# A change to a kernel

A Trainium2 kernel in Tile. Each change is traced through the code before it is run; then its result is given, and at the end why.

## The inputs

From the reference program:

~~~python
kernel_name = 'mk_decoder_postln_d2_seqx_r4_c6d460'
~~~

The reference program's inputs, by name, type and shape:

~~~text
x: float32 [4, 512, 512]
ctx_1024: float32 [4, 512, 256]
L0_attn_q_w: float32 [512, 512]
L0_attn_q_b: float32 [512]
L0_attn_k_w: float32 [512, 512]
L0_attn_k_b: float32 [512]
L0_attn_v_w: float32 [512, 512]
L0_attn_v_b: float32 [512]
L0_attn_o_w: float32 [512, 512]
L0_attn_o_b: float32 [512]
L0_xattn_in_proj_w: float32 [512, 256]
L0_xattn_conv_w: float32 [512, 1, 4]
L0_xattn_conv_b: float32 [512]
L0_xattn_x_proj_w: float32 [48, 512]
L0_xattn_dt_proj_w: float32 [512, 16]
L0_xattn_dt_proj_b: float32 [512]
L0_xattn_A_log: float32 [512, 16]
L0_xattn_D: float32 [512]
L0_ffn_w_fc: float32 [1280, 512]
L0_ffn_w_proj: float32 [512, 1280]
L1_attn_weight_qkv: float32 [768, 512]
L1_attn_weight_proj: float32 [512, 512]
L1_xattn_Wq: float32 [512, 2048]
L1_xattn_Wk: float32 [256, 2048]
L1_xattn_Wv: float32 [256, 2048]
L1_xattn_Wo: float32 [2048, 512]
L1_xattn_gq: float32 [128]
L1_xattn_gk: float32 [128]
L1_ffn_lut: float32 [16]
L1_ffn_gate_idx: int32 [1376, 512]
L1_ffn_up_idx: int32 [1376, 512]
L1_ffn_down_idx: int32 [512, 1376]
~~~

## The kernel

This version passes the check below.

~~~python
from collections import deque
from contextlib import ExitStack
import numpy as np
import concourse.bass as bass
import concourse.tile as tile
from concourse import mybir
from concourse.masks import make_identity
from concourse._compat import with_exitstack
F32 = mybir.dt.float32
F32R = mybir.dt.float32r
I32 = mybir.dt.int32
AF = mybir.ActivationFunctionType
ALU = mybir.AluOpType
AX = mybir.AxisListType
NB = 4
T = 512
D = 512
SP_QUADS = (
    (-2.321687378756357, 0.43240706918640565),
    (-1.4247363777333693, 2.702104908211726),
    (-0.0822521082478041, 3.2574703000495675),
    (1.0093577039499766, 1.1060629067889431),
)
SP_LEAD = 0.005232681294100975
FILL = dict(pre=(1, 1, 1, 1), mid=(2, 2, 1, 1), qkv=(1, 1, 0, 0), out=((1, 1), (1, 1), (0, 0), (0, 0)), rms=(1, 1, 0, 0))
F1_IN = (None, None, 0, 1)
LUT_AT = 2
MAGIC = 1597463040.0
SQ128 = 11.313708498984761
@with_exitstack
def decoder_kernel(ctx: ExitStack, tc: tile.TileContext, a: dict, out: bass.AP):
    nc = tc.nc
    V, S, G, PE, DM = nc.vector, nc.scalar, nc.gpsimd, nc.tensor, nc.sync
    def pool(name, bufs, **kw):
        return ctx.enter_context(tc.tile_pool(name=name, bufs=bufs, **kw))
    cpool = pool("c", 1)
    psa = pool("psa", 1, space=bass.MemoryType.PSUM)
    psm = pool("psm", 4, space=bass.MemoryType.PSUM)
    dram = pool("dr", 1, space=bass.MemoryType.DRAM)
    sb = pool("sb", 2)
    def mm_ps():
        return psm.tile([128, 512], F32, tag="mm", name="mmps")
    def tile2(tag, bufs, dt=F32, shape=(128, 512)):
        return sb.tile(list(shape), dt, tag=tag, name=tag, bufs=bufs)
    def tmp():
        return tile2("tmp", 5)
    ident = cpool.tile([128, 128], F32, name="ident")
    make_identity(nc, ident[:])
    ones32 = cpool.tile([128, 32], F32, name="ones32")
    V.memset(ones32[:], 1.0 / 128)
    onesN = cpool.tile([128, 128], F32, name="onesN")
    V.memset(onesN[:], 1.0)
    ones2 = cpool.tile([128, 128], F32R, name="ones2")
    V.tensor_copy(ones2[:], onesN[:])
    mask32 = cpool.tile([128, 128], F32, name="mask32")
    V.memset(mask32[:], 0.0)
    mask4 = cpool.tile([128, 4], F32, name="mask4")
    V.memset(mask4[:], 0.0)
    for j in range(4):
        V.memset(mask32[32 * j:32 * j + 32, 32 * j:32 * j + 32], 1.0)
        V.memset(mask4[32 * j:32 * j + 32, j:j + 1], 1.0)
    def cload(name, shape):
        t = cpool.tile(list(shape), F32, name="c_" + name)
        DM.dma_start(t[:], a[name])
        return t
    conv_w = cload("conv_w", (128, 4, 4))
    conv_b = cload("conv_b", (128, 4))
    dtb = cload("dt_b", (128, 4))
    Dp = cload("Dp", (128, 4))
    V.tensor_scalar(Dp[:], Dp[:], 0.5, None, ALU.mult)
    Aneg = cload("A_log", (128, 64))
    S.activation(Aneg[:], Aneg[:], AF.Exp)
    V.tensor_scalar(Aneg[:], Aneg[:], -1.0, None, ALU.mult)
    xpw = cload("x_projT", (128, 4, 128))
    bq = cload("q_b", (128, 4))
    xsc = cpool.tile([128, 1], F32, name="xsc")
    V.memset(xsc[:], 0.5)
    V.tensor_reduce(xsc[0:32, :], ident[0:32, 16:32], AX.X, ALU.add)
    V.tensor_scalar(xsc[0:32, :], xsc[0:32, :], -0.25, 0.5, ALU.mult, ALU.add)
    nbq = cpool.tile([128, 4], F32, name="nbq")
    V.tensor_scalar(nbq[:], bq[:], -1.0, None, ALU.mult)
    spc = cpool.tile([128, 4], F32, name="spc")
    for i, (qa, _) in enumerate(SP_QUADS):
        V.memset(spc[:, i:i + 1], qa)
    browt = cpool.tile([66, 512], F32R, name="browt")
    dtw = cload("dt_projT", (128, 128))
    brow = {}
    dA = []
    NDA = 2
    for i in range(NDA):
        t = cpool.tile([128, 2, 512], F32, name=f"dA{i}")
        G.memset(t[:, :, 0:1], 0.0)
        dA.append(t)
    dA_i = [0]
    gqk = cpool.tile([128, 1], F32, name="gqk")
    nguard = cpool.tile([128, 1], F32, name="nguard")
    lutb = cpool.tile([128, 16], F32, name="lutb")
    lutd = cpool.tile([128, 8], F32, name="lutd")
    def consts_brow():
        for bi, nm in enumerate(("k_b", "v_b", "o_b")):
            p0 = 32 * bi
            r0 = tmp()
            hi, lo = tile2("hh", 3, F32R), tile2("hl", 3, F32R)
            DM.dma_start(r0[0:1, :], a[nm])
            V.tensor_copy(hi[0:1, :], r0[0:1, :])
            V.tensor_tensor(lo[0:1, :], r0[0:1, :], hi[0:1, :], ALU.subtract)
            DM.dma_start(browt[p0:p0 + 1, :].bitcast(F32), hi[0:1, :].bitcast(F32))
            DM.dma_start(browt[p0 + 1:p0 + 2, :].bitcast(F32), lo[0:1, :].bitcast(F32))
            brow[nm] = (ones2[p0:p0 + 2, :], browt[p0:p0 + 2, :])
    def consts_late():
        gq = cload("gq", (128, 1))
        gk = cload("gk", (128, 1))
        V.tensor_tensor(gqk[:], gq[:], gk[:], ALU.mult)
        DM.dma_start(lutb[:], a["lut"].broadcast_to([128, 16]))
        lv = lutb[:].rearrange("p (j two) -> p j two", two=2)
        V.tensor_tensor(lutd[:], lv[:, :, 1], lv[:, :, 0], ALU.subtract)
        grow = tmp()
        DM.dma_start(grow[:, 0:128], a["gq_row"].broadcast_to([128, 128]))
        DM.dma_start(grow[:, 128:256], a["gk_row"].broadcast_to([128, 128]))
        V.tensor_tensor(grow[:, 0:128], grow[:, 0:128], grow[:, 128:256], ALU.mult)
        V.scalar_tensor_tensor(grow[:, 128:256], grow[:, 0:128], -1.0, grow[:, 0:128], ALU.mult, ALU.max)
        V.tensor_reduce(nguard[:], grow[:, 128:256], AX.X, ALU.max)
        V.tensor_scalar(nguard[:], nguard[:], -SQ128, 60.0, ALU.mult, ALU.add)
        V.tensor_scalar(nguard[:], nguard[:], 0.0, None, ALU.min)
    def dscr(name, shape, dt=F32):
        return dram.tile(list(shape), dt, name="d_" + name, tag="d_" + name)
    NCH = dict(q_w=4, k_w=4, v_w=4, o_w=4, in_w=2, wq_a=4, wkv_a=2, wp_a=4,
               Wq=16, Wk=8, Wv=8, Wo=16, gate=10, up=10, down=10)
    wsc = {k: [dscr(f"{k}{c}", (128, 2, 512)) for c in range(n)] for k, n in NCH.items()}
    wsc["gateL"] = [dscr("gateL", (128, 2, 384))]
    wsc["upL"] = [dscr("upL", (128, 2, 384))]
    wsc["downL"] = [dscr("downL", (96, 2, 512))]
    wsc["fc"] = [dscr(f"fc{c}", (128, 512)) for c in range(10)]
    wsc["pj"] = [dscr(f"pj{c}", (128, 512)) for c in range(10)]
    wsc["ctx"] = [dscr(f"ctx{c}", (128, 2, 512)) for c in range(8)]
    x1_d = [[dscr(f"x1_{b}_{k}", (128, 512)) for k in range(4)] for b in range(NB)]
    xs_d = [[dscr(f"xs_{b}_{k}", (128, 512)) for k in range(4)] for b in range(NB)]
    xo_d = [[dscr(f"xo_{b}_{k}", (128, 512)) for k in range(4)] for b in range(NB)]
    bc_d = [dscr(f"bc{b}", (32, 512)) for b in range(NB)]
    K_d = [[dscr(f"K{b}_{h}", (128, 2, 512)) for h in range(16)] for b in range(NB)]
    V_d = [[[dscr(f"V{b}_{g}_{k}", (128, 4, 129)) for k in range(4)] for g in range(4)] for b in range(NB)]
    sk_d = [[dscr(f"sk{b}_{g}", (4, 512)) for g in range(4)] for b in range(NB)]
    sq_d = [[dscr(f"sq{b}_{g}", (4, 512)) for g in range(4)] for b in range(NB)]
    rq_d = [[dscr(f"rq{b}_{g}", (4, 512)) for g in range(4)] for b in range(NB)]
    kv_d = [[dscr(f"kv{b}_{k}", (128, 256)) for k in range(4)] for b in range(NB)]
    def split_raw(src, hi, lo, p=128):
        raw = tile2("xe", 2)
        DM.dma_start(raw[:p], src)
        S.copy(hi, raw[:p])
        G.tensor_tensor(lo, raw[:p], hi, ALU.subtract)
    have = set()
    def wload(name, c, p=128, w=512, keep=True):
        t = sb.tile([128, 2, w], F32R, tag="wst", name="wst", bufs=6)
        if (name, c) in have or name in ("gate", "up", "down", "gateL", "upL", "downL"):
            DM.dma_start(t[:p].bitcast(F32), wsc[name][c])
        else:
            split_raw(a[name][c], t[:p, 0, :], t[:p, 1, :], p)
            if keep:
                G.dma_start(wsc[name][c], t[:p].bitcast(F32))
                have.add((name, c))
        return t
    tern = {}
    def tern_stats(name):
        acc = cpool.tile([128, 10], F32, name="ta_" + name)
        for c in range(10):
            raw = tile2("rb", 2)
            DM.dma_start(raw[:], a[name][c])
            S.activation(raw[:], raw[:], AF.Abs, accum_out=acc[:, c:c + 1])
        s1 = cpool.tile([128, 1], F32, name="ts_" + name)
        V.tensor_reduce(s1[:], acc[:], AX.X, ALU.add)
        ps = mm_ps()
        PE.matmul(ps[:, 0:1], onesN[:], s1[:], start=True, stop=True)
        m = cpool.tile([128, 3], F32, name="tm_" + name)
        V.tensor_scalar(m[:, 0:1], ps[:, 0:1], 1.0 / 655360.0, 1e-5, ALU.mult, ALU.max)
        V.tensor_scalar(m[:, 1:2], m[:, 0:1], 0.7, None, ALU.mult)
        V.tensor_scalar(m[:, 2:3], m[:, 1:2], -1.0, None, ALU.mult)
        tern[name] = m
    def tern_scale():
        s = cpool.tile([128, 1], F32, name="tsc")
        mf, mp = tern["fc"], tern["pj"]
        V.tensor_tensor(s[:], mf[:, 0:1], mf[:, 0:1], ALU.mult)
        V.tensor_tensor(s[:], s[:], mp[:, 0:1], ALU.mult)
        tern["all"] = s
    def tern_prep(name):
        m = tern[name]
        for c in range(10):
            for o in (0, 256):
                q = sb.tile([128, 256], F32, tag="l_leaf", name="l_leaf", bufs=4)
                lt = sb.tile([128, 256], F32, tag="l_bit", name="l_bit", bufs=4)
                raw = q[:]
                DM.dma_start(raw, a[name][c][:, o:o + 256])
                V.tensor_scalar(lt[:], raw, m[:, 2:3], None, ALU.is_lt)
                V.scalar_tensor_tensor(q[:], raw, m[:, 1:2], lt[:], ALU.is_gt, ALU.subtract)
                G.dma_start(wsc[name][c][:, o:o + 256], q[:])
    def tern_load(name, c):
        q = tile2("pt", 4, F32R)
        DM.dma_start(q[:].bitcast(F32), wsc[name][c])
        return q
    def prep_lut(name, c, p=128, w=512):
        hw = w // 2
        for o in (0, hw):
            bits = []
            for k in range(4):
                bits.append(sb.tile([128, 256], I32, tag="l_bit", name="l_bit", bufs=4))
            idx = bits[3]
            DM.dma_start(idx[:p, :hw], a[name][c][:, o:o + hw])
            for k in range(4):
                V.tensor_scalar(bits[k][:p, :hw], idx[:p, :hw], 1 << k, None, ALU.bitwise_and)
            st = []
            for j in range(8):
                t = sb.tile([128, 256], F32, tag="l_leaf", name="l_leaf", bufs=4)
                if j % 2 == 0:
                    S.activation(t[:p, :hw], bits[0][:p, :hw], AF.Identity,
                                 scale=lutd[:p, j:j + 1], bias=lutb[:p, 2 * j:2 * j + 1])
                else:
                    G.tensor_scalar(t[:p, :hw], bits[0][:p, :hw], lutd[:p, j:j + 1],
                                    lutb[:p, 2 * j:2 * j + 1], ALU.mult, ALU.add)
                cur = (t, 0)
                while st and st[-1][1] == cur[1]:
                    lo_t, lev = st.pop()
                    V.copy_predicated(lo_t[:p, :hw], bits[lev + 1][:p, :hw], cur[0][:p, :hw])
                    cur = (lo_t, lev + 1)
                st.append(cur)
            w_t = st[0][0]
            hl = sb.tile([128, 2, 256], F32R, tag="l_hl", name="l_hl", bufs=1)
            S.copy(hl[:p, 0, :hw], w_t[:p, :hw])
            G.tensor_tensor(hl[:p, 1, :hw], w_t[:p, :hw], hl[:p, 0, :hw], ALU.subtract)
            G.dma_start(wsc[name][c][:, :, o:o + hw], hl[:p, :, :hw].bitcast(F32))
    def mm3(ps, lh, ll, rh, rl, start, stop):
        PE.matmul(ps, lh, rh, start=start, stop=False)
        PE.matmul(ps, lh, rl, start=False, stop=False)
        PE.matmul(ps, ll, rh, start=False, stop=stop)
    def rsqrt(src, w, eps, post=None):
        m = sb.tile([128, 16], F32, tag="rs_m", name="rs_m", bufs=3)
        hv = sb.tile([128, 16], F32, tag="rs_h", name="rs_h", bufs=3)
        y = sb.tile([128, 16], F32, tag="rs_y", name="rs_y", bufs=4)
        t = sb.tile([128, 16], F32, tag="rs_t", name="rs_t", bufs=3)
        it = sb.tile([128, 16], I32, tag="rs_i", name="rs_i", bufs=3)
        V.tensor_scalar(m[:, :w], src, eps, None, ALU.add)
        V.tensor_scalar(hv[:, :w], m[:, :w], -0.5, None, ALU.mult)
        V.tensor_scalar(it[:, :w], m[:, :w].bitcast(I32), 1, None, ALU.logical_shift_right)
        V.tensor_scalar(y[:, :w].bitcast(I32), it[:, :w], -1.0, MAGIC, ALU.mult, ALU.add)
        for i in range(3):
            V.tensor_tensor(t[:, :w], y[:, :w], y[:, :w], ALU.mult)
            V.tensor_tensor(t[:, :w], t[:, :w], hv[:, :w], ALU.mult)
            V.scalar_tensor_tensor(y[:, :w], t[:, :w], 1.5, y[:, :w], ALU.add, ALU.mult)
        if post is not None:
            V.tensor_scalar(y[:, :w], y[:, :w], post, None, ALU.mult)
        return y
    def ln_stats(mv, k, x):
        st = sb.tile([128, 6], F32, tag="bst", name="bst", bufs=4)
        V.bn_stats(st[:], x)
        V.bn_aggr(mv[:, k, :], st[:])
    def new_mv():
        return sb.tile([128, 4, 2], F32, tag="mv", name="mv", bufs=3)
    def ln_apply(x, mv, k, r, eng):
        if eng is V:
            V.tensor_scalar(x, x, mv[:, k, 0:1], r[:, k:k + 1], ALU.subtract, ALU.mult)
        else:
            nm = sb.tile([128, 1], F32, tag="nm", name="nm", bufs=4)
            V.scalar_tensor_tensor(nm[:], mv[:, k, 0:1], -1.0, r[:, k:k + 1], ALU.mult, ALU.mult)
            if eng is S:
                S.activation(x, x, AF.Identity, scale=r[:, k:k + 1], bias=nm[:])
            else:
                G.tensor_scalar(x, x, r[:, k:k + 1], nm[:], ALU.mult, ALU.add)
    def layernorm(xr, engs=(None, None, None, None)):
        mv = new_mv()
        for tb in range(4):
            ln_stats(mv, tb, xr[:, tb, :])
        r = rsqrt(mv[:, :, 1], 4, 1e-5)
        for tb in range(4):
            ln_apply(xr[:, tb, :], mv, tb, r, engs[tb] or V)
    def ln1(x):
        mv = new_mv()
        ln_stats(mv, 0, x)
        r = rsqrt(mv[:, 0:1, 1], 1, 1e-5)
        ln_apply(x, mv, 0, r, V)
    def new_xT():
        h = sb.tile([128, 4, 512], F32R, tag="xTh", name="xTh", bufs=1)
        l = sb.tile([128, 4, 512], F32R, tag="xTl", name="xTl", bufs=1)
        return h, l
    def transpose_split(src, h, l):
        ps = mm_ps()
        for fb in range(4):
            PE.transpose(ps[:, fb * 128:(fb + 1) * 128], src[:, fb * 128:(fb + 1) * 128], ident[:])
        pv = ps[:].rearrange("p (f t) -> p f t", f=4)
        S.copy(h, pv)
        V.tensor_tensor(l, pv, h, ALU.subtract)
    def to_xT(src):
        h, l = new_xT()
        for tb in range(4):
            ts = slice(tb * 128, tb * 128 + 128)
            transpose_split(src(tb), h[:, :, ts], l[:, :, ts])
        return h, l
    def accs():
        return [psa.tile([128, 512], F32, tag=f"acc{i}", name=f"acc{i}") for i in range(4)]
    fillers = deque()
    def fill(n=1):
        for _ in range(n):
            if fillers:
                fillers.popleft()()
    ow = []
    def load_ow():
        for kb in range(4):
            if kb < 2:
                t = tile2("kt", 2, F32R, (128, 2, 512))
                hi, lo = t[:, 0, :], t[:, 1, :]
            else:
                hi, lo = tile2("qh", 2, F32R)[:], tile2("ql", 2, F32R)[:]
            split_raw(a["o_w"][kb], hi, lo)
            ow.append((hi, lo))
    def stage_A(b):
        h, l = new_xT()
        for kb in range(4):
            raw = tmp()
            DM.dma_start(raw[:], a["xT"][b, kb])
            S.copy(h[:, kb, :], raw[:])
            G.tensor_tensor(l[:, kb, :], raw[:], h[:, kb, :], ALU.subtract)
        qp = []
        for ob in range(4):
            w = wload("q_w", ob)
            ps = mm_ps()
            for kb in range(4):
                ks = slice(kb * 128, kb * 128 + 128)
                mm3(ps[:], w[:, 0, ks], w[:, 1, ks], h[:, kb, :], l[:, kb, :], kb == 0, kb == 3)
            t, e = tile2("qg", 6), tmp()
            S.activation(e[:], ps[:], AF.Relu, scale=-1.0, bias=nbq[:, ob:ob + 1])
            S.activation(e[:], e[:], AF.Exp, scale=-1.0)
            S.activation(t[:], ps[:], AF.Relu, bias=bq[:, ob:ob + 1])
            G.tensor_tensor(t[:], t[:], e[:], ALU.add)
            qp.append(t)
            yield
        kw = [wload("k_w", kb) for kb in range(4)]
        kp = []
        for tb in range(4):
            ts = slice(tb * 128, tb * 128 + 128)
            ps = mm_ps()
            PE.matmul(ps[:], *brow["k_b"], start=True, stop=False)
            for kb in range(4):
                mm3(ps[:], h[:, kb, ts], l[:, kb, ts], kw[kb][:, 0, :], kw[kb][:, 1, :], False, kb == 3)
            t, e = tile2("pt", 4), tmp()
            S.activation(e[:], ps[:], AF.Relu, scale=-1.0)
            S.activation(e[:], e[:], AF.Exp, scale=-1.0)
            V.scalar_tensor_tensor(t[:], ps[:], 0.0, e[:], ALU.max, ALU.add)
            kp.append(t)
            yield
        vw = [wload("v_w", kb) for kb in range(4)]
        vv = []
        for tb in range(4):
            ts = slice(tb * 128, tb * 128 + 128)
            ps = mm_ps()
            PE.matmul(ps[:], *brow["v_b"], start=True, stop=False)
            for kb in range(4):
                mm3(ps[:], h[:, kb, ts], l[:, kb, ts], vw[kb][:, 0, :], vw[kb][:, 1, :], False, kb == 3)
            t = tile2("sq", 4, shape=(128, 4, 129))
            S.copy(t[:, :, 0:128], ps[:].rearrange("p (g e) -> p g e", g=4))
            G.memset(t[:, :, 128:129], 1.0)
            vv.append(t)
            yield
        kvt = tile2("vh", 2, shape=(128, 4, 132))
        kvm = [kvt[:, g, :] for g in range(4)]
        for g in range(4):
            ps = mm_ps()
            gs = slice(g * 128, g * 128 + 128)
            for tb in range(4):
                PE.matmul(ps[:, 0:129], kp[tb][:, gs], vv[tb][:, g, :], start=tb == 0, stop=tb == 3)
            t = kvm[g]
            V.tensor_tensor(t[:, 0:128], ps[:, 0:128], mask32[:], ALU.mult)
            V.tensor_scalar(t[:, 128:132], mask4[:], ps[:, 128:129], None, ALU.mult)
        yield
        prev = None
        for tb in range(5):
            nxt = None
            if tb < 4:
                ts = slice(tb * 128, tb * 128 + 128)
                at = tmp()
                for hf in range(2):
                    ps = mm_ps()
                    for g2 in range(2):
                        g = 2 * hf + g2
                        PE.matmul(ps[:, g2 * 132:g2 * 132 + 132], qp[g][:, ts], kvm[g], start=True, stop=True)
                    pv = ps[:, 0:264].rearrange("p (g e) -> p g e", g=2)
                    rz = sb.tile([128, 2, 4], F32, tag="A_rz", name="A_rz", bufs=4)
                    V.tensor_scalar(rz[:], pv[:, :, 128:132], 1e-6, None, ALU.add)
                    V.reciprocal(rz[:], rz[:])
                    V.tensor_tensor(
                        at[:, hf * 256:hf * 256 + 256].rearrange("p (g h d) -> p g h d", g=2, h=4),
                        pv[:, :, 0:128].rearrange("p g (h d) -> p g h d", h=4),
                        rz[:].unsqueeze(3).broadcast_to([128, 2, 4, 32]), ALU.mult)
                nxt = (tb, at)
            if prev is not None:
                ptb, pat = prev
                ah, al = tile2("hh", 3, F32R, (128, 4, 128)), tile2("hl", 3, F32R, (128, 4, 128))
                transpose_split(pat[:], ah[:], al[:])
                xt = tile2("on", 2)
                DM.dma_start(xt[:], a["x_tok"][b][:, ptb, :])
                ps = mm_ps()
                PE.matmul(ps[:], *brow["o_b"], start=True, stop=False)
                for kb in range(4):
                    mm3(ps[:], ah[:, kb, :], al[:, kb, :], ow[kb][0], ow[kb][1], False, kb == 3)
                V.tensor_tensor(xt[:], ps[:], xt[:], ALU.add)
                ln1(xt[:])
                DM.dma_start(x1_d[b][ptb], xt[:])
            prev = nxt
            yield
    mst = {}
    def units_MP(b):
        st = {}
        def start():
            st["u"] = sb.tile([128, 4, 512], F32, tag="M_u", name="M_u", bufs=1)
            st["dt"] = sb.tile([128, 4, 512], F32, tag="M_dt", name="M_dt", bufs=1)
            st["v"] = sb.tile([128, 4, 512], F32, tag="M_v", name="M_v", bufs=1)
            mst[b] = st
        def conv(d2):
            if d2 == 0:
                start()
            u = st["u"]
            ct = [wload("ctx", 2 * b + kb) for kb in range(2)]
            w = [wload("in_w", kb) for kb in range(2)]
            for db in (2 * d2, 2 * d2 + 1):
                dsl = slice(db * 128, db * 128 + 128)
                ps = mm_ps()
                for kb in range(2):
                    mm3(ps[:], w[kb][:, 0, dsl], w[kb][:, 1, dsl], ct[kb][:, 0, :], ct[kb][:, 1, :],
                        kb == 0, kb == 1)
                pad = tile2("rms", 1, shape=(128, 516))
                G.memset(pad[:, 0:3], 0.0)
                S.copy(pad[:, 3:515], ps[:])
                c = tmp()
                V.tensor_scalar(c[:], pad[:, 0:512], conv_w[:, db, 0:1], conv_b[:, db:db + 1], ALU.mult, ALU.add)
                for j in range(1, 4):
                    V.scalar_tensor_tensor(c[:], pad[:, j:j + 512], conv_w[:, db, j:j + 1], c[:], ALU.mult, ALU.add)
                th = tmp()
                S.activation(th[:], c[:], AF.Tanh, scale=0.5)
                V.scalar_tensor_tensor(u[:, db, :], th[:], 1.0, c[:], ALU.add, ALU.mult)
        def xproj():
            u = st["u"]
            ps = mm_ps()
            for db in range(4):
                PE.matmul(ps[:], xpw[:, db, :], u[:, db, :], start=db == 0, stop=db == 3)
            xd = tile2("M_xd", 1)
            S.activation(xd[:], ps[:], AF.Identity, scale=xsc[:])
            DM.dma_start(bc_d[b][0:16, :], xd[16:32, :])
            DM.dma_start(bc_d[b][16:32, :], xd[48:64, :])
            st["xd"] = xd
        def dtp(db):
            u, dt, v, xd = st["u"], st["dt"], st["v"], st["xd"]
            dsl = slice(db * 128, db * 128 + 128)
            ps = mm_ps()
            rs = slice(32 * db, 32 * db + 16)
            PE.matmul(ps[:], dtw[rs, :], xd[rs, :], start=True, stop=True)
            e, acc = tmp(), tmp()
            S.activation(e[:], ps[:], AF.Abs, bias=dtb[:, db:db + 1])
            S.activation(e[:], e[:], AF.Exp, scale=-1.0)
            V.tensor_scalar(dt[:, db, :], ps[:], dtb[:, db:db + 1], 0.0, ALU.add, ALU.max)
            for i, (_, qb) in enumerate(SP_QUADS):
                q = tmp()
                S.activation(q[:], e[:], AF.Square, bias=spc[:, i:i + 1])
                V.scalar_tensor_tensor(acc[:], q[:], qb, e[:] if i == 0 else acc[:], ALU.add, ALU.mult)
            V.scalar_tensor_tensor(dt[:, db, :], acc[:], SP_LEAD, dt[:, db, :], ALU.mult, ALU.add)
            G.tensor_tensor(v[:, db, :], u[:, db, :], dt[:, db, :], ALU.mult)
            G.tensor_scalar(u[:, db, :], u[:, db, :], Dp[:, db:db + 1], 0.0, ALU.mult, ALU.add)
        return [lambda: conv(0), lambda: conv(1), xproj] + [lambda db=db: dtp(db) for db in range(4)]
    def stage_M(b):
        y, dt, v = mst[b]["u"], mst[b]["dt"], mst[b]["v"]
        for n2 in range(8):
            Bt = sb.tile([128, 2, 512], F32, tag="M_BC", name="M_BC", bufs=3)
            Ct = sb.tile([128, 2, 512], F32, tag="M_BC", name="M_BC", bufs=3)
            DM.dma_start(Bt[:], bc_d[b][2 * n2:2 * n2 + 2, :].rearrange("(o n) t -> o n t", o=1).broadcast_to([128, 2, 512]))
            DM.dma_start(Ct[:], bc_d[b][16 + 2 * n2:18 + 2 * n2, :].rearrange("(o n) t -> o n t", o=1).broadcast_to([128, 2, 512]))
            for db in range(4):
                da = dA[dA_i[0] % NDA]
                dA_i[0] += 1
                for j in range(2):
                    n = 2 * n2 + j
                    S.activation(da[:, j, 1:512], dt[:, db, 1:512], AF.Exp, scale=Aneg[:, db * 16 + n:db * 16 + n + 1])
                s = sb.tile([128, 2, 512], F32, tag="M_s", name="M_s", bufs=2)
                V.tensor_tensor(s[:], v[:, db:db + 1, :].broadcast_to([128, 2, 512]), Bt[:], ALU.mult)
                sf = s[:].rearrange("p n t -> p (n t)")
                V.tensor_tensor_scan(sf, da[:].rearrange("p n t -> p (n t)"), sf, 0.0, ALU.mult, ALU.add)
                V.tensor_tensor(s[:], s[:], Ct[:], ALU.mult)
                G.tensor_tensor(y[:, db, :], s[:, 0, :], y[:, db, :], ALU.add)
                G.tensor_tensor(y[:, db, :], s[:, 1, :], y[:, db, :], ALU.add)
    def stage_G(b):
        y = mst[b]["u"]
        xr = sb.tile([128, 4, 512], F32, tag="xr", name="xr", bufs=1)
        for k in range(4):
            DM.dma_start(xr[:, k, :], x1_d[b][k])
        for db in range(4):
            sg = tmp()
            S.activation(sg[:], xr[:, db, :], AF.Tanh, scale=0.5)
            V.scalar_tensor_tensor(sg[:], sg[:], 1.0, xr[:, db, :], ALU.add, ALU.mult)
            V.scalar_tensor_tensor(y[:, db, :], sg[:], 0.5, y[:, db, :], ALU.mult, ALU.mult)
        for lb in range(4):
            ps = mm_ps()
            for db in range(4):
                PE.transpose(ps[:, db * 128:db * 128 + 128], y[:, db, lb * 128:lb * 128 + 128], ident[:])
            V.tensor_tensor(xr[:, lb, :], ps[:], xr[:, lb, :], ALU.add)
        layernorm(xr, (V, S, V, G))
        return xr
    def stage_F0(xr, side):
        h, l = to_xT(lambda tb: xr[:, tb, :])
        acc = accs()
        prev = None
        for c in range(11):
            nxt = None
            if c < 10:
                w = tern_load("fc", c)
                ps = mm_ps()
                for kb in range(4):
                    ks = slice(kb * 128, kb * 128 + 128)
                    PE.matmul(ps[:], w[:, ks], h[:, kb, :], start=kb == 0, stop=False)
                    PE.matmul(ps[:], w[:, ks], l[:, kb, :], start=False, stop=kb == 3)
                r = tmp()
                S.activation(r[:], ps[:], AF.Relu)
                hh, hl = tile2("hh", 3, F32R), tile2("hl", 3, F32R)
                S.activation(hh[:], r[:], AF.Square)
                V.scalar_tensor_tensor(r[:], ps[:], 0.0, r[:], ALU.max, ALU.mult)
                V.tensor_tensor(hl[:], r[:], hh[:], ALU.subtract)
                nxt = (hh, hl, tern_load("pj", c))
            if prev is not None:
                hh, hl, wp = prev
                for tb in range(4):
                    ts = slice(tb * 128, tb * 128 + 128)
                    PE.matmul(acc[tb][:], hh[:, ts], wp[:], start=c == 1, stop=False)
                    PE.matmul(acc[tb][:], hl[:, ts], wp[:], start=False, stop=c == 10)
            prev = nxt
            if side and c >= 2:
                side.popleft()()
        while side:
            side.popleft()()
        for tb in range(4):
            V.scalar_tensor_tensor(xr[:, tb, :], acc[tb][:], tern["all"][:], xr[:, tb, :], ALU.mult, ALU.add)
        layernorm(xr, (V, S, V, G))
    def stage_L1A_qkv(b, xr):
        h, l = to_xT(lambda tb: xr[:, tb, :])
        wq = [wload("wq_a", kb) for kb in range(4)]
        wkv = [wload("wkv_a", c) for c in range(2)]
        qs = []
        for tb in range(4):
            ts = slice(tb * 128, tb * 128 + 128)
            psq = mm_ps()
            for kb in range(4):
                mm3(psq[:], h[:, kb, ts], l[:, kb, ts], wq[kb][:, 0, :], wq[kb][:, 1, :], kb == 0, kb == 3)
            psk = mm_ps()
            for kb in range(4):
                c, o = kb // 2, (kb % 2) * 256
                mm3(psk[:, 0:256], h[:, kb, ts], l[:, kb, ts], wkv[c][:, 0, o:o + 256], wkv[c][:, 1, o:o + 256],
                    kb == 0, kb == 3)
            q = tile2("pt", 4)
            S.copy(q[:], psq[:])
            if tb % 2 == 0:
                own = tile2("rb", 2, shape=(128, 2, 256))
            S.copy(own[:, tb % 2, :], psk[:, 0:256])
            if b < NB - 1:
                S.dma_start(kv_d[b][tb], own[:, tb % 2, :])
            qs.append((q, own[:, tb % 2, :]))
        return qs
    def load_kv(b, tb):
        kvs = []
        for j in range(b):
            if (tb * b + j) % 2 == 0:
                kvl[0] = tile2("qg", 6, shape=(128, 2, 256))
            t = kvl[0][:, (tb * b + j) % 2, :]
            DM.dma_start(t, kv_d[j][tb])
            kvs.append(t)
        return kvs
    kvl = [None]
    def stage_L1A_att(b, tbs, qs):
        n, m = b + 1, len(tbs)
        kvs = [load_kv(b, tb) + [qs[tb][1]] for tb in tbs]
        sc = sb.tile([128, 2, 4, 16], F32, tag="L_sc", name="L_sc", bufs=2)
        for j in range(n):
            for i, tb in enumerate(tbs):
                pr = tile2("qh", 2)
                q4 = qs[tb][0][:].rearrange("p (k r d) -> p k r d", k=4, r=4)
                kj = kvs[i][j][:, 0:128].rearrange("p (k d) -> p k d", k=4).unsqueeze(2).broadcast_to([128, 4, 4, 32])
                V.tensor_tensor(pr[:].rearrange("p (k r d) -> p k r d", k=4, r=4), q4, kj, ALU.mult)
                V.tensor_reduce(sc[:, i, j, :], pr[:].rearrange("p (h d) -> p h d", h=16), AX.X, ALU.add)
        mx = sb.tile([128, 2, 16], F32, tag="L_mx", name="L_mx", bufs=2)
        sm = sb.tile([128, 2, 16], F32, tag="L_sm", name="L_sm", bufs=2)
        def over_j(dst, op):
            if n == 1:
                V.tensor_copy(dst[:, :m, :], sc[:, :m, 0, :])
            else:
                V.tensor_tensor(dst[:, :m, :], sc[:, :m, 0, :], sc[:, :m, 1, :], op)
                for j in range(2, n):
                    V.tensor_tensor(dst[:, :m, :], dst[:, :m, :], sc[:, :m, j, :], op)
        over_j(mx, ALU.max)
        s = sc[:, :m, :n, :]
        V.tensor_tensor(s, s, mx[:, :m, :].unsqueeze(2).broadcast_to([128, m, n, 16]), ALU.subtract)
        S.activation(s, s, AF.Exp, scale=float(1.0 / np.sqrt(32.0)))
        over_j(sm, ALU.add)
        V.reciprocal(sm[:, :m, :], sm[:, :m, :])
        V.tensor_tensor(s, s, sm[:, :m, :].unsqueeze(2).broadcast_to([128, m, n, 16]), ALU.mult)
        os_ = []
        for i in range(m):
            o = tile2("on", 2)
            for j in range(n):
                dst = o if j == 0 else tile2("qh", 2)
                pj = sc[:, i, j, :].rearrange("p (k r) -> p k r", k=4).unsqueeze(3).broadcast_to([128, 4, 4, 32])
                vj = kvs[i][j][:, 128:256].rearrange("p (k d) -> p k d", k=4).unsqueeze(2).broadcast_to([128, 4, 4, 32])
                V.tensor_tensor(dst[:].rearrange("p (k r d) -> p k r d", k=4, r=4), pj, vj, ALU.mult)
                if j > 0:
                    G.tensor_tensor(o[:], dst[:], o[:], ALU.add)
            os_.append(o)
        return os_
    def stage_L1A_out(b, tbs, os_, xr):
        ohl = []
        for o in os_:
            oh, ol = tile2("hh", 3, F32R, (128, 4, 128)), tile2("hl", 3, F32R, (128, 4, 128))
            transpose_split(o[:], oh[:], ol[:])
            ohl.append((oh, ol))
        wp = [wload("wp_a", kb) for kb in range(4)]
        for tb, (oh, ol) in zip(tbs, ohl):
            ps = mm_ps()
            for kb in range(4):
                mm3(ps[:], oh[:, kb, :], ol[:, kb, :], wp[kb][:, 0, :], wp[kb][:, 1, :], kb == 0, kb == 3)
            V.tensor_tensor(xr[:, tb, :], ps[:], xr[:, tb, :], ALU.add)
    def rms_rows(sqs, dst):
        ps = mm_ps()
        for j in range(4):
            PE.matmul(ps[32 * j:32 * j + 32, :], ones32[:], sqs[j][:], start=True, stop=True)
        t = tile2("rms", 1)
        S.copy(t[:], ps[:])
        S.dma_start(dst, t[0:128:32, :])
    def unit_KV(b, g):
        ct = [wload("ctx", 2 * b + kb) for kb in range(2)]
        wk = [wload("Wk", 2 * g + kb) for kb in range(2)]
        sqs = []
        for hd in range(4):
            hs = slice(hd * 128, hd * 128 + 128)
            ps = mm_ps()
            for kb in range(2):
                mm3(ps[:], wk[kb][:, 0, hs], wk[kb][:, 1, hs], ct[kb][:, 0, :], ct[kb][:, 1, :], kb == 0, kb == 1)
            sq = tile2("sq", 4)
            S.activation(sq[:], ps[:], AF.Square)
            sqs.append(sq)
            kt = tile2("kt", 2, F32R, (128, 2, 512))
            S.copy(kt[:, 0, :], ps[:])
            V.tensor_tensor(kt[:, 1, :], ps[:], kt[:, 0, :], ALU.subtract)
            DM.dma_start(K_d[b][4 * g + hd], kt[:].bitcast(F32))
        wv = [wload("Wv", 2 * g + kb) for kb in range(2)]
        for kvb in range(4):
            ks = slice(kvb * 128, kvb * 128 + 128)
            ps = mm_ps()
            for kb in range(2):
                mm3(ps[:], ct[kb][:, 0, ks], ct[kb][:, 1, ks], wv[kb][:, 0, :], wv[kb][:, 1, :], kb == 0, kb == 1)
            t = tile2("vh", 2, shape=(128, 4, 132))[:, :, 0:129]
            S.copy(t[:, :, 0:128], ps[:].rearrange("p (g e) -> p g e", g=4))
            G.memset(t[:, :, 128:129], 1.0)
            S.dma_start(V_d[b][g][kvb], t[:])
            if kvb == 0:
                rms_rows(sqs, sk_d[b][g])
    def units_KV(b):
        return [lambda g=g: unit_KV(b, g) for g in range(4)]
    LOOK = 6
    def stage_X(b, xr, hook=None):
        for k in range(4):
            DM.dma_start(xs_d[b][k], xr[:, k, :])
        h, l = to_xT(lambda tb: xr[:, tb, :])
        acc = accs()
        qg, rks, sqs, qn = {}, {}, {}, {}
        def proj(i):
            g, hd = i // 4, i % 4
            ps = mm_ps()
            w = wload("Wq", i)
            for kb in range(4):
                ks = slice(kb * 128, kb * 128 + 128)
                mm3(ps[:], w[:, 0, ks], w[:, 1, ks], h[:, kb, :], l[:, kb, :], kb == 0, kb == 3)
            sq = tile2("sq", 4)
            S.activation(sq[:], ps[:], AF.Square)
            sqs[i] = sq
            t = tile2("qg", 6)
            S.activation(t[:], ps[:], AF.Identity, scale=gqk[:])
            qg[i] = t
            if hd == 3:
                rms_rows([sqs[4 * g + j] for j in range(4)], sq_d[b][g])
                cq = sb.tile([128, 16], F32, tag="cq", name="cq", bufs=2)
                DM.dma_start(cq[:], sq_d[b][g][:].rearrange("h (p c) -> (h p) c", c=16))
                r = rsqrt(cq[:], 16, 1e-5)
                DM.dma_start(rq_d[b][g][:].rearrange("h (p c) -> (h p) c", c=16), r[:])
                ck = sb.tile([128, 16], F32, tag="ck", name="ck", bufs=2)
                DM.dma_start(ck[:], sk_d[b][g][:].rearrange("h (k p) -> p (h k)", p=128))
                rk = sb.tile([128, 16], F32, tag="rk", name="rk", bufs=3)
                V.tensor_copy(rk[:], rsqrt(ck[:], 16, 1e-5, post=1.0 / SQ128)[:])
                rks[g] = rk
        def norm(i):
            g, hd = i // 4, i % 4
            rb = tile2("rb", 2)
            DM.dma_start(rb[:], rq_d[b][g][hd:hd + 1, :].broadcast_to([128, 512]))
            t = qg.pop(i)
            V.tensor_tensor(t[:], t[:], rb[:], ALU.mult)
            qh, ql = tile2("qh", 2, F32R), tile2("ql", 2, F32R)
            S.copy(qh[:], t[:])
            G.tensor_tensor(ql[:], t[:], qh[:], ALU.subtract)
            qn[i] = (qh, ql)
        def score(i):
            g, hd = i // 4, i % 4
            kt = tile2("kt", 2, F32R, (128, 2, 512))
            DM.dma_start(kt[:].bitcast(F32), K_d[b][i])
            qh, ql = qn.pop(i)
            pt = []
            for kvb in range(4):
                ks = slice(kvb * 128, kvb * 128 + 128)
                ps = mm_ps()
                mm3(ps[:], kt[:, 0, ks], kt[:, 1, ks], qh[:], ql[:], True, True)
                p = tile2("pt", 4)
                S.activation(p[:], ps[:], AF.Exp, scale=rks[g][:, 4 * hd + kvb:4 * hd + kvb + 1], bias=nguard[:])
                pt.append(p)
            return pt
        def pv(i, pt):
            g, hd = i // 4, i % 4
            vt = tile2("vh", 2, shape=(128, 4, 132))[:, :, 0:129]
            for k in range(4):
                DM.dma_start(vt[:, k, :], V_d[b][g][k][:, hd, :])
            on = tile2("on", 2)
            for q2 in range(2):
                ps = mm_ps()
                for j in range(2):
                    qs = slice((2 * q2 + j) * 128, (2 * q2 + j) * 128 + 128)
                    for kvb in range(4):
                        PE.matmul(ps[:, j * 129:j * 129 + 129], pt[kvb][:, qs], vt[:, kvb, :],
                                  start=kvb == 0, stop=kvb == 3)
                pv_ = ps[:, 0:258].rearrange("p (i e) -> p i e", i=2)
                rz = sb.tile([128, 2, 1], F32, tag="X_rz", name="X_rz", bufs=4)
                V.reciprocal(rz[:], pv_[:, :, 128:129])
                V.tensor_tensor(on[:, q2 * 256:q2 * 256 + 256].rearrange("p (i e) -> p i e", i=2),
                                pv_[:, :, 0:128], rz[:].broadcast_to([128, 2, 128]), ALU.mult)
            return on
        def trn(on):
            oh, ol = tile2("hh", 3, F32R, (128, 4, 128)), tile2("hl", 3, F32R, (128, 4, 128))
            transpose_split(on[:], oh[:], ol[:])
            return oh, ol
        def wo(i, o2):
            oh, ol = o2
            w = wload("Wo", i)
            for tb in range(4):
                mm3(acc[tb][:], oh[:, tb, :], ol[:, tb, :], w[:, 0, :], w[:, 1, :], i == 0, i == 15)
        for i in range(4):
            proj(i)
        fill(FILL["rms"][b])
        for i in range(4, LOOK):
            proj(i)
        norm(0)
        on = None
        for i in range(16):
            pt = score(i)
            o2 = trn(on) if i else None
            if i + LOOK < 16:
                proj(i + LOOK)
            if i + 1 < 16:
                norm(i + 1)
            if hook is not None and i == 11:
                hook()
            if i:
                wo(i - 1, o2)
            on = pv(i, pt)
        wo(15, trn(on))
        return acc
    def stage_X_end(b, acc):
        for tb in range(4):
            t = tile2("xe", 2)
            DM.dma_start(t[:], xs_d[b][tb])
            V.tensor_tensor(t[:], acc[tb][:], t[:], ALU.add)
            ln1(t[:])
            DM.dma_start(xo_d[b][tb], t[:])
    def stage_F1(b):
        def get(tb):
            t = tile2("xe", 2)
            DM.dma_start(t[:], xo_d[b][tb])
            return t[:]
        h, l = to_xT(get)
        yield
        acc = accs()
        prev = None
        for c in range(12):
            nxt = None
            if c < 11:
                last = c == 10
                m = 96 if last else 128
                sfx, cc = ("L", 0) if last else ("", c)
                pss = []
                for nm in ("gate", "up"):
                    w = wload(nm + sfx, cc, w=4 * m)
                    ps = mm_ps()
                    for kb in range(4):
                        ks = slice(kb * m, kb * m + m)
                        mm3(ps[:m, :], w[:, 0, ks], w[:, 1, ks], h[:, kb, :], l[:, kb, :], kb == 0, kb == 3)
                    pss.append(ps)
                s = tmp()
                S.activation(s[:m, :], pss[0][:m, :], AF.Tanh, scale=0.5)
                V.scalar_tensor_tensor(s[:m, :], s[:m, :], 1.0, pss[0][:m, :], ALU.add, ALU.mult)
                V.tensor_tensor(s[:m, :], s[:m, :], pss[1][:m, :], ALU.mult)
                hh, hl = tile2("hh", 3, F32R), tile2("hl", 3, F32R)
                S.copy(hh[:m, :], s[:m, :])
                V.tensor_tensor(hl[:m, :], s[:m, :], hh[:m, :], ALU.subtract)
                nxt = (hh, hl, wload("down" + sfx, cc, p=m), m)
            if prev is not None:
                hh, hl, wd, m = prev
                for tb in range(4):
                    ts = slice(tb * 128, tb * 128 + 128)
                    mm3(acc[tb][:], hh[:m, ts], hl[:m, ts], wd[:m, 0, :], wd[:m, 1, :], c == 1, c == 11)
            prev = nxt
            yield
        if b == NB - 1:
            xr = sb.tile([128, 4, 512], F32, tag="xr", name="xr", bufs=1)
            for tb in range(4):
                DM.dma_start(xr[:, tb, :], xo_d[b][tb])
            for tb in range(4):
                V.scalar_tensor_tensor(xr[:, tb, :], acc[tb][:], 0.5, xr[:, tb, :], ALU.mult, ALU.add)
            layernorm(xr, (V, S, G, V))
            ts_ = [xr[:, tb, :] for tb in range(4)]
        for tb in range(4):
            if b < NB - 1:
                t = tile2("xe", 2)
                DM.dma_start(t[:], xo_d[b][tb])
                V.scalar_tensor_tensor(t[:], acc[tb][:], 0.5, t[:], ALU.mult, ALU.add)
                ln1(t[:])
                src = t[:]
            else:
                src = ts_[tb]
            DM.dma_start(out[b * 512 + tb * 128:b * 512 + tb * 128 + 128, :], src)
    mp = deque(units_MP(0))
    consts_brow()
    gens = stage_A(0)
    for i in range(13):
        next(gens)
        if mp and i >= 1:
            mp.popleft()()
    load_ow()
    consts_late()
    tern_stats("fc")
    tern_stats("pj")
    tern_scale()
    tern_prep("fc")
    tern_prep("pj")
    for b in range(1, NB):
        nxt = stage_A(b)
        for i in range(5):
            next(gens, None)
            next(nxt)
        next(gens, None)
        for i in range(8):
            next(nxt)
        gens = nxt
    for _ in gens:
        pass
    stage_M(0)
    luts = [(nm, c, 128, 512) for c in range(10) for nm in ("gate", "up", "down")]
    luts += [("gateL", 0, 128, 384), ("upL", 0, 128, 384), ("downL", 0, 96, 512)]
    for b in range(NB):
        fillers.extend(units_KV(b))
    xr = stage_G(0)
    for b in range(NB):
        fill(FILL["pre"][b])
        stage_F0(xr, deque(units_MP(b + 1)) if b + 1 < NB else deque())
        fill(FILL["mid"][b])
        qs = stage_L1A_qkv(b, xr)
        f1 = stage_F1(F1_IN[b]) if F1_IN[b] is not None else iter(())
        fill(FILL["qkv"][b])
        if b == LUT_AT:
            for x in luts:
                prep_lut(*x)
        for _ in range(3):
            next(f1, None)
        for k, tbs in enumerate(((0, 1), (2, 3))):
            os_ = stage_L1A_att(b, tbs, qs)
            for _ in range(4):
                next(f1, None)
            stage_L1A_out(b, tbs, os_, xr)
            fill(FILL["out"][b][k])
        layernorm(xr, (V, S, V, G))
        for _ in f1:
            pass
        last = stage_F1(NB - 2) if b == NB - 1 else None
        acc = stage_X(b, xr, None if last is None else lambda: next(last))
        if b + 1 < NB:
            stage_M(b + 1)
            xr = stage_G(b + 1)
        stage_X_end(b, acc)
    f1 = stage_F1(NB - 1)
    for _ in range(11):
        next(last)
    next(f1)
    for _ in last:
        pass
    for _ in f1:
        pass
def _kmajor(wT):
    return wT.reshape(-1, 128, wT.shape[1])
def _layout(i):
    def oblk(wT, nblk):
        return wT.reshape(4, 128, nblk, 128).transpose(2, 1, 0, 3).reshape(nblk, 128, 512)
    def col4(v):
        return v.reshape(4, 128).T
    d = {}
    x = i["x"]
    d["x_tok"] = x.reshape(4, 4, 128, 512).transpose(0, 2, 1, 3)
    d["xT"] = x.transpose(0, 2, 1).reshape(4, 4, 128, 512)
    d["ctx"] = i["ctx_1024"].transpose(0, 2, 1).reshape(8, 128, 512)
    d["q_w"] = oblk(i["L0_attn_q_w"].T, 4)
    for k in "kvo":
        d[k + "_w"] = _kmajor(i[f"L0_attn_{k}_w"].T)
        d[k + "_b"] = i[f"L0_attn_{k}_b"].reshape(1, 512)
    d["q_b"] = col4(i["L0_attn_q_b"])
    d["in_w"] = _kmajor(i["L0_xattn_in_proj_w"].T)
    d["conv_w"] = i["L0_xattn_conv_w"].reshape(4, 128, 4).transpose(1, 0, 2)
    d["conv_b"] = col4(i["L0_xattn_conv_b"])
    xp, dt_ = i["L0_xattn_x_proj_w"], range(16)
    d["x_projT"] = xp[[*dt_, *range(16, 32), *dt_, *range(32, 48), *dt_, *range(32, 48), *dt_, *range(32, 48)]].T.reshape(4, 128, 128).transpose(1, 0, 2)
    d["dt_projT"] = np.zeros((4, 32, 128), np.float32)
    d["dt_projT"][:, 0:16, :] = i["L0_xattn_dt_proj_w"].reshape(4, 128, 16).transpose(0, 2, 1)
    d["dt_projT"] = d["dt_projT"].reshape(128, 128)
    d["dt_b"] = col4(i["L0_xattn_dt_proj_b"])
    d["A_log"] = i["L0_xattn_A_log"].reshape(4, 128, 16).transpose(1, 0, 2).reshape(128, 64)
    d["Dp"] = col4(i["L0_xattn_D"])
    d["fc"] = oblk(i["L0_ffn_w_fc"].T, 10)
    d["pj"] = _kmajor(i["L0_ffn_w_proj"].T)
    wqkv = i["L1_attn_weight_qkv"].reshape(4, 6, 32, 512)
    d["wq_a"] = _kmajor(wqkv[:, 0:4].reshape(512, 512).T)
    kv = np.concatenate([wqkv[:, 4].reshape(128, 512), wqkv[:, 5].reshape(128, 512)], 0).T
    d["wkv_a"] = kv.reshape(2, 2, 128, 256).transpose(0, 2, 1, 3).reshape(2, 128, 512)
    d["wp_a"] = _kmajor(i["L1_attn_weight_proj"].T)
    def grp(w):
        kb = w.shape[0] // 128
        return w.reshape(kb, 128, 4, 512).transpose(2, 0, 1, 3).reshape(4 * kb, 128, 512)
    d["Wq"] = oblk(i["L1_xattn_Wq"], 16)
    d["Wk"] = grp(i["L1_xattn_Wk"])
    d["Wv"] = grp(i["L1_xattn_Wv"])
    d["Wo"] = _kmajor(i["L1_xattn_Wo"])
    d["gq"] = i["L1_xattn_gq"].reshape(128, 1)
    d["gk"] = i["L1_xattn_gk"].reshape(128, 1)
    d["gq_row"] = i["L1_xattn_gq"].reshape(1, 128)
    d["gk_row"] = i["L1_xattn_gk"].reshape(1, 128)
    d["lut"] = i["L1_ffn_lut"].reshape(1, 16)
    for nm in ("gate", "up"):
        w = i[f"L1_ffn_{nm}_idx"].T
        d[nm] = oblk(w[:, :1280], 10)
        d[nm + "L"] = w[:, 1280:].reshape(4, 128, 96).transpose(1, 0, 2).reshape(1, 128, 384)
    w = i["L1_ffn_down_idx"].T
    d["down"] = w[:1280].reshape(10, 128, 512)
    d["downL"] = w[1280:].reshape(1, 96, 512)
    return d
def kernel(**inputs):
    import concourse.bacc as _bacc
    import concourse.tile as _tile
    from concourse.bass_utils import run_bass_kernel_spmd as _run
    arrays = {"in_" + k: np.ascontiguousarray(v)
              for k, v in _layout({k: np.asarray(v) for k, v in inputs.items()}).items()}
    nc = _bacc.Bacc("TRN2", target_bir_lowering=False, num_devices=1)
    args = {k[3:]: nc.dram_tensor(k, v.shape, mybir.dt.from_np(v.dtype), kind="ExternalInput").ap()
            for k, v in arrays.items()}
    o = nc.dram_tensor("out_0", (2048, 512), F32, kind="ExternalOutput").ap()
    with _tile.TileContext(nc) as tc:
        decoder_kernel(tc, args, o)
    r = _run(nc, [arrays], core_ids=[0])
    return np.asarray(r.results[0]["out_0"]).reshape(4, 512, 512)
~~~

## The check

Each version is built for the chip and then run in the instruction-level simulator with its race detector on. The run must end, and the outputs must be finite and agree with the reference within bounds. A version can fail by a data race, a semaphore race, a deadlock, NaN or inf, wrong values, a read of memory that it has not written, or a refusal by the build. The simulator fills memory that was never written with NaN and refuses most reads of bytes that still belong to an earlier tile. Tile gives a tile its slot at its first write; tiles of one tag take their slots in the order in which the code first writes them, while other ready work may be reordered; a deadlock over slots is found when the kernel is built.

## Change 1, to the kernel above

~~~diff
--- before.py
+++ after.py
@@ -22,7 +22,7 @@
     (1.0093577039499766, 1.1060629067889431),
 )
 SP_LEAD = 0.005232681294100975
-FILL = dict(pre=(1, 1, 1, 1), mid=(2, 2, 1, 1), qkv=(1, 1, 0, 0), out=((1, 1), (1, 1), (0, 0), (0, 0)), rms=(1, 1, 0, 0))
+FILL = dict(A=((1,), (1,), (1,)), pre=(1, 1, 1, 0), mid=(1, 1, 1, 1), qkv=(1, 1, 0, 0), out=((1, 1), (1, 0), (0, 0), (0, 0)), rms=(1, 1, 1, 0))
 F1_IN = (None, None, 0, 1)
 LUT_AT = 2
 MAGIC = 1597463040.0
@@ -303,8 +303,9 @@
     def load_ow():
         for kb in range(4):
             if kb < 2:
-                t = tile2("kt", 2, F32R, (128, 2, 512))
-                hi, lo = t[:, 0, :], t[:, 1, :]
+                if kb == 0:
+                    t = sb.tile([128, 4, 512], F32R, tag="xr", name="ow", bufs=1)
+                hi, lo = t[:, 2 * kb, :], t[:, 2 * kb + 1, :]
             else:
                 hi, lo = tile2("qh", 2, F32R)[:], tile2("ql", 2, F32R)[:]
             split_raw(a["o_w"][kb], hi, lo)
@@ -821,6 +822,8 @@
             else:
                 src = ts_[tb]
             DM.dma_start(out[b * 512 + tb * 128:b * 512 + tb * 128 + 128, :], src)
+    for b in range(NB):
+        fillers.extend(units_KV(b))
     mp = deque(units_MP(0))
     consts_brow()
     gens = stage_A(0)
@@ -843,14 +846,14 @@
         next(gens, None)
         for i in range(8):
             next(nxt)
+            if i in FILL["A"][b - 1]:
+                fill(1)
         gens = nxt
     for _ in gens:
         pass
     stage_M(0)
     luts = [(nm, c, 128, 512) for c in range(10) for nm in ("gate", "up", "down")]
     luts += [("gateL", 0, 128, 384), ("upL", 0, 128, 384), ("downL", 0, 96, 512)]
-    for b in range(NB):
-        fillers.extend(units_KV(b))
     xr = stage_G(0)
     for b in range(NB):
         fill(FILL["pre"][b])
~~~

### Trace

1. The hunks, in order.
   - `FILL` gains `A=((1,),(1,),(1,))` and changes `pre`, `mid`, `out`, `rms`; these are only counts of `unit_KV` calls.
   - `load_ow`: `kb` 0 and 1 move from tag `kt` (2 slots) to one `[128, 4, 512]` F32R tile of tag `xr` (1 slot).
   - `fillers.extend(units_KV(b))` moves ahead of stage A.
   - In the `for b in range(1, NB)` loop, `fill(1)` follows `next(nxt)` when `i == 1`. This touches `wst`, `mm`, `sq`, `kt`, `vh`, `rms`, and DRAM `wsc`, `K_d`, `V_d`, `sk_d`.
   - The old `extend` goes.

2. Do the fill counts still precede their uses? `stage_X(b)` needs 4(b+1) units. Stage A gives 3. For b=0, `pre` 1, `mid` 1, `qkv` 1, `out` 2 make 8, and `rms` makes 9. For b=1, 1+1+1+1 make 13, and `rms` 14. For b=2, `pre` and `mid` make 16. The needs are 4, 8, 12, 16, so every K and V block is written before it is read. `fill` tolerates an empty deque.

3. Is the `xr` slot clear for `ow`? The tile is 4·512·4 = 8192 bytes per partition, the same as `xr`, so the pool does not grow. At `kb == 1` the name `t` still holds the tile of `kb == 0`; the indices are 0,1 and 2,3, all inside 4. Its writers are `S.copy` and `G.tensor_tensor` into SBUF, legal for both engines. The first other `xr` tile is written in `stage_G(0)`, after `for _ in gens: pass`, so the last reader `mm3(... ow[kb][0], ow[kb][1] ...)` stands earlier and the release comes before the reuse. `kt` is thereby free for `unit_KV`, while `qh` and `ql` stay held, and `unit_KV` does not use them.

4. Where exactly does the new fill fall? `stage_A` yields 4 times for q, 4 for k, 4 for v, once for kv, 5 times for attention. The five `next(nxt)` calls of the first loop run q0 to q3, and at the fifth load `kw` and do k tb=0. In the second loop i=0 is k tb=1, i=1 is k tb=2, i=2 is k tb=3. The unit is therefore written between k tb=2 and k tb=3, for b=1, 2 and 3 alike.

5. What is live in `wst` (6 slots) there? `kw = [wload("k_w", kb) for kb in range(4)]` holds 4, and all four are read again at tb=3 by `mm3(ps[:], h[:, kb, ts], ..., kw[kb][:, 0, :], ...)`. `unit_KV` then takes `ct` (2 tiles) and `wk` (2 tiles). With `ct` the count is 4+2 = 6, full. `wk[0]` is the seventh and needs a release from `kw` or `ct`.

6. Can either be released? `ct` is read by the unit's own matmuls, which need `wk`. `kw` needs the tb=3 matmuls. Could the scheduler move those ahead of the stalled load, as ready work? Their output is `ps = mm_ps()`, tag `mm`. Tiles of one tag are first written in code order, and the unit's first `ps = mm_ps()` stands before the one of tb=3. That first write is `mm3(ps[:], wk[kb][:, 0, hs], ...)`, which cannot start without `wk[0]`.

7. The cycle is: the `wk[0]` load waits for a `kw` release; that release waits for k tb=3; k tb=3 waits its turn in `mm` behind the unit's first projection; that projection waits for `wk[0]`. Four `mm` slots do not help, because the order rather than the number blocks it.

8. Does the original placement confirm the count? During stage A(0), `conv` takes 2+2 `wst` tiles, but at i=1 and i=2, between q steps, where the `w` of the finished step has no later reader. In the later phases, `fill` meets no held `down` tile: 0+4 = 4. Only the new position meets four held weights.

9. Other tags at the new fill: `sq` has no live `vv` of this batch, and the previous batch's `kvt` in `vh` is done, since `gens` ended one call earlier. `rms` is free after the conv units. These places add no second fault.

10. Forecast: the moved `ow` is sound, but the unit placed between k tb=2 and tb=3 needs 8 `wst` tiles from 6 slots, with the `mm` order closing the loop. It holds on every schedule and appears at b=1 when slots are allotted in the build, before any value is computed. A deadlock is expected.

Verdict before the run: it deadlocks (chance of passing: 4 in 100).

### Result

The version deadlocked.

~~~text
DeadlockException: Deadlock detected!
Tile xe_1932 (needed by I-1933, InstDMACopy from kernel.py::148) is waiting for a slot of tag 'xe' (without tag= or offset=, a tile's tag is its name) of pool 'sb' (bufs=2); all of that tag's slots are held by xe_1868, xe_1874.
Tile xr_4033 (needed by I-4034, InstDMACopy from kernel.py::489) is waiting for a slot of tag 'xr' (without tag= or offset=, a tile's tag is its name) of pool 'sb' (bufs=1); all of that tag's slots are held by ow_1079.
Tile wst_1867 (needed by I-1870, InstTensorCopy from kernel.py::149) is waiting for a slot of tag 'wst' (without tag= or offset=, a tile's tag is its name) of pool 'sb' (bufs=6); all of that tag's slots are held by wst_1798, wst_1800, wst_1802, wst_1804, wst_1863, wst_1865.
Tile on_2369 (needed by I-2370, InstDMACopy from kernel.py::397) is waiting for a slot of tag 'on' (without tag= or offset=, a tile's tag is its name) of pool 'sb' (bufs=2); all of that tag's slots are held by on_2197, on_2283.
If the tiles on a line above must be live at the same time, raise bufs= for their tag or give some of them another tag.
  line 958, in kernel: with _tile.TileContext(nc) as tc:
~~~

## Trying a fix

Steps 5 to 7 hold. `wst_1867` waits behind `wst_1798` to `wst_1804`, the four `kw`, and `wst_1863`, `wst_1865`, the `ct` pair; `ow_1079` is only held behind the stall. The unit can stand after k tb=3 and before `vw` and `vv`: i=2.

~~~diff
--- before.py
+++ after.py
@@ -23,5 +23,5 @@
 )
 SP_LEAD = 0.005232681294100975
-FILL = dict(A=((1,), (1,), (1,)), pre=(1, 1, 1, 0), mid=(1, 1, 1, 1), qkv=(1, 1, 0, 0), out=((1, 1), (1, 0), (0, 0), (0, 0)), rms=(1, 1, 1, 0))
+FILL = dict(A=((2,), (2,), (2,)), pre=(1, 1, 1, 0), mid=(1, 1, 1, 1), qkv=(1, 1, 0, 0), out=((1, 1), (1, 0), (0, 0), (0, 0)), rms=(1, 1, 1, 0))
 F1_IN = (None, None, 0, 1)
 LUT_AT = 2
~~~

After i=2 no `kw` tile has a later reader, so its four slots can pass to `wk` and `wv`; the unit itself peaks at six. `vw` is not loaded and no `vv` holds `sq`, whose four slots the unit needs. `pt` holds `kp`, which the unit does not touch, and the previous `kvt` has left `vh`. The three units and all later counts stay. The remaining risk is a fault in the moved `ow` that the deadlock hid, which looks small. Chance of passing: 91 in 100.

The patched version passed the check.

The pass confirms that, with the unit after i=2, the build completes and the outputs agree; the patched version was not run on a chip. The patch cures the fault for the check and keeps all three units, giving up only their place between k tb=2 and tb=3. By the code, i=7 would likely serve too, since `vw` and `vv` have been read by then. The moved `ow` passed only together with the other hunks.

## Why change 1 failed

The deciding rule is the tag order that the check states: tiles of one tag are first written in code order, so other ready work cannot take the unit's turn in `mm`. Before the change, `fillers` was extended after stage A had ended, so no `unit_KV` met the four `kw` tiles while they still had a reader.

On a chip. The build stops while the instructions are being ordered, so no program exists and nothing reaches a chip.

The trace in hindsight. The trace reached the real cause. Steps 4 to 7 decided it, and they hold: the position, the slot count and the `mm` order. Step 2 recounts correctly: 3 units from stage A, then 9, 14 and 16 against needs of 4, 8, 12 and 16. Step 1 is wrong to call all the `FILL` entries counts: those of `A` are values of `i`, the places at which one unit is written, as step 4 reads them. Its tag list leaves out `xe`, which `split_raw` takes for the unit's `Wk` and `Wv` loads. In step 9 `gens` ends before i=0, so two `next(nxt)` calls lie between its end and the fill; `vh` is free there all the same.

The patched version also bears out steps 2 and 3, since it keeps the other fill counts and the `ow` tile in tag `xr` unchanged. The wait on tag `xr` was therefore a consequence of the blocked attention steps and no second fault.

To carry over. When a unit of work is interleaved into a generator, count the slots of each shared tag whose tiles still have readers after that exact yield, and check whether those readers depend, directly or through other tiles, on a first write that stands behind a stalled first write of the unit in the same tag.
